# A change to a kernel

A Trainium2 kernel in Tile for eight cores. Each change is traced through the code before it is run; then its result is given, and at the end why.

## The inputs

From the reference program:

~~~python
kernel_name = 'mk_decoder_postln_d1_seqx_r4_727fcc'
~~~

The reference program's inputs, by name, type and shape, before any split over the cores:

~~~text
x: bfloat16 [8, 256, 256]
ctx_1024: bfloat16 [8, 256, 256]
L0_attn_Wqkv: bfloat16 [768, 256]
L0_attn_bqkv: bfloat16 [768]
L0_attn_Wo: bfloat16 [256, 256]
L0_attn_bo: bfloat16 [256]
L0_xattn_Wq: bfloat16 [256, 256]
L0_xattn_bq: bfloat16 [256]
L0_xattn_Wk: bfloat16 [256, 256]
L0_xattn_bk: bfloat16 [256]
L0_xattn_Wv: bfloat16 [256, 256]
L0_xattn_bv: bfloat16 [256]
L0_xattn_gamma: bfloat16 [256]
L0_xattn_beta: bfloat16 [256]
L0_ffn_w_router: bfloat16 [256, 8]
L0_ffn_wi: bfloat16 [8, 256, 1024]
L0_ffn_wo: bfloat16 [8, 1024, 256]
~~~

## The kernel

This version passes the check below.

~~~python
import numpy as np
import concourse.bass as bass
from concourse import mybir
BF = mybir.dt.bfloat16
F32 = mybir.dt.float32
I32 = mybir.dt.int32
U32 = mybir.dt.uint32
AF = mybir.ActivationFunctionType
ALU = mybir.AluOpType
AX = mybir.AxisListType
ALL8 = [list(range(8))]
CORES = ("core_a", "core_b", "hbm")
def input_shard_spec():
    return {
        "x": (CORES, None, None),
        "ctx_1024": (CORES, None, None),
        "L0_ffn_wi": (CORES, None, None),
        "L0_ffn_wo": (CORES, None, None),
    }
def kernel(tc, ins, outs):
    nc = tc.nc
    out = outs[0]
    with (
        tc.sbuf_pool(name="sb", bufs=1) as sb,
        tc.sbuf_pool(name="wk", bufs=4) as wk,
        tc.psum_pool(name="psc", bufs=1) as psc,
        tc.psum_pool(name="pst", bufs=4) as pst,
    ):
        def T(shape, dt, name):
            return sb.tile(shape, dt, name=name)
        def PS(shape, dt=F32):
            return pst.tile(shape, dt, name="ps", tag="ps")
        def bank(s, shape):
            return psc.tile(shape, F32, name="sc", tag="sc%d" % s)
        def mm(o, l, r, start, stop):
            nc.tensor.matmul(o, lhsT=l, rhs=r, start=start, stop=stop)
        def rows(ap):
            return ap.rearrange("(a p) f -> p a f", p=128)
        def load(eng, shape, name, src):
            t = T(shape, BF, name)
            eng.dma_start(out=t[:], in_=src)
            return t
        onesb = T([128, 256], BF, "onesb")
        nc.vector.memset(onesb[:], 1.0)
        brow = T([128, 5, 256], BF, "brow")
        nc.vector.memset(brow[:], 0.0)
        wq_src = ins["L0_attn_Wqkv"]
        x_n = load(nc.sync, [128, 2, 256], "x_n", rows(ins["x"][0]))
        wq_a = load(nc.scalar, [128, 2, 256], "wq_a", rows(wq_src[0:256, :]))
        wk_a = load(nc.sync, [128, 2, 256], "wk_a", rows(wq_src[256:512, :]))
        nc.scalar.preload_act_table_set("natural_log_exp_and_others")
        bcol = load(nc.sync, [128, 6], "bcol", ins["L0_attn_bqkv"].rearrange("(a p) -> p a", p=128))
        wv_a = load(nc.sync, [128, 2, 256], "wv_a", rows(wq_src[512:768, :]))
        c_n = load(nc.sync, [128, 2, 256], "c_n", rows(ins["ctx_1024"][0]))
        wx = {}
        nc.sync.dma_start(out=brow[0:1, 0, :], in_=ins["L0_attn_bqkv"][512:768].unsqueeze(0))
        nc.sync.dma_start(out=brow[0:1, 1, :], in_=ins["L0_xattn_bk"][:].unsqueeze(0))
        wx["k"] = load(nc.sync, [128, 2, 256], "wxk", rows(ins["L0_xattn_Wk"]))
        wx["v"] = load(nc.sync, [128, 2, 256], "wxv", rows(ins["L0_xattn_Wv"]))
        wo_a = load(nc.sync, [128, 2, 256], "wo_a", rows(ins["L0_attn_Wo"]))
        wx["q"] = load(nc.sync, [128, 2, 256], "wxq", rows(ins["L0_xattn_Wq"]))
        for i, k in ((2, "L0_xattn_bv"), (3, "L0_attn_bo"), (4, "L0_xattn_bq")):
            nc.sync.dma_start(out=brow[0:1, i, :], in_=ins[k][:].unsqueeze(0))
        bx = {k: brow[:, i, :] for i, k in enumerate(("sv", "k", "v", "o", "q"))}
        bqcol = load(nc.sync, [128, 2], "bqcol", ins["L0_xattn_bq"].rearrange("(a p) -> p a", p=128))
        gam = load(nc.sync, [128, 256], "gam", ins["L0_xattn_gamma"][:].partition_broadcast(128))
        bet = load(nc.sync, [128, 256], "bet", ins["L0_xattn_beta"][:].partition_broadcast(128))
        wr = load(nc.sync, [128, 2, 8], "wr", rows(ins["L0_ffn_w_router"]))
        wi = load(nc.sync, [128, 2, 1024], "wi", rows(ins["L0_ffn_wi"][0]))
        wo = load(nc.sync, [128, 8, 256], "wo", rows(ins["L0_ffn_wo"][0]))
        NEG = -1.0e30
        def sel(o, i, pattern, op, base, cm, fill=0.0):
            nc.gpsimd.affine_select(out=o, in_=i, pattern=pattern, compare_op=op, fill=fill, base=base, channel_multiplier=cm)
        zerob = T([128, 256], BF, "zerob")
        nc.vector.memset(zerob[:], 0.0)
        ident = T([128, 128], BF, "ident")
        sel(ident[:], onesb[:, 0:128], [[-1, 128]], ALU.is_equal, 0, 1)
        pi = T([128, 1], I32, "pi")
        nc.gpsimd.iota(pi[:], pattern=[[0, 1]], base=0, channel_multiplier=1)
        pb = T([128, 1], I32, "pb")
        nc.vector.tensor_single_scalar(out=pb[:], in_=pi[:], scalar=16, op=ALU.bitwise_and)
        mkE = T([128, 1], F32, "mkE")
        nc.vector.tensor_single_scalar(out=mkE[:], in_=pb[:], scalar=0.0, op=ALU.is_equal)
        mkO = T([128, 1], F32, "mkO")
        nc.vector.tensor_single_scalar(out=mkO[:], in_=pb[:], scalar=16.0, op=ALU.is_equal)
        ncau = T([128, 128], BF, "ncau")
        sel(ncau[:], zerob[:, 0:128], [[1, 128]], ALU.is_ge, 0, -1, NEG)
        nslf = T([128, 2, 2, 64], BF, "nslf")
        sel(nslf[:, 0, 0, :], zerob[:, 0:64], [[1, 64]], ALU.is_ge, 0, -1, NEG)
        nbnd = nslf[:, 0, 1, :]
        sel(nbnd, zerob[:, 0:64], [[-1, 64]], ALU.is_ge, -1, 1, NEG)
        sel(nbnd, nbnd, [[1, 64]], ALU.is_ge, 64, -1, NEG)
        nc.gpsimd.tensor_copy(out=nslf[:, 1, :, :], in_=nbnd.unsqueeze(1).to_broadcast([128, 2, 64]))
        va = T([128, 3, 16, 17], BF, "va")
        nc.gpsimd.memset(va[:, :, :, 16:17], 1.0)
        cva = T([128, 2, 16, 17], BF, "cva")
        nc.gpsimd.memset(cva[:, :, :, 16:17], 1.0)
        nhalf = T([128, 1], F32, "nhalf")
        nc.gpsimd.memset(nhalf[:], -0.5)
        epsb = T([128, 1], F32, "epsb")
        nc.gpsimd.memset(epsb[:], 1e-5)
        alow = T([128, 128], BF, "alow")
        negs = T([128, 128], BF, "negs")
        nc.gpsimd.memset(negs[:], -1.0)
        sel(alow[:], negs[:], [[-1, 128]], ALU.is_ge, -1, 1)
        iot = T([128, 160], BF, "iot")
        nc.gpsimd.iota(iot[:], pattern=[[1, 160]], base=1, channel_multiplier=0, allow_small_or_imprecise_dtypes=True)
        iot8 = T([128, 8], F32, "iot8")
        nc.gpsimd.iota(iot8[:], pattern=[[1, 8]], base=0, channel_multiplier=0, allow_small_or_imprecise_dtypes=True)
        scg = T([128, 32], F32, "scg")
        nc.gpsimd.memset(scg[:], 1.0)
        nc.gpsimd.memset(scg[:, 0:1], 0.0)
        nc.gpsimd.memset(scg[:, 16:17], 0.0)
        def evac(eng, o, i):
            if eng == "v":
                nc.vector.tensor_copy(out=o, in_=i)
            else:
                nc.scalar.copy(out=o, in_=i)
        def transp(dst, srcs, eng="v"):
            p = PS([128, len(srcs), 128], BF)
            for i, s in enumerate(srcs):
                nc.tensor.transpose(p[:, i, :], s, ident[:])
            evac(eng, dst, p[:])
        def blocks(t):
            return [t[:, a, b * 128:(b + 1) * 128] for b in range(2) for a in range(2)]
        def sq(t):
            return t[:].rearrange("p b (a t) -> p b a t", a=2)
        def proj_N(W, src, t0, bias=None):
            p = PS([128, 256])
            mm(p[:], src[:, 0, t0:t0 + 128], W[:, 0, :], True, False)
            mm(p[:], src[:, 1, t0:t0 + 128], W[:, 1, :], False, bias is None)
            if bias is not None:
                mm(p[:], onesb[:, 0:128], bias, False, True)
            return p
        def heads(ap):
            return ap.rearrange("p (h d) -> p h d", d=16)
        def warm(n, src):
            w = PS([128, 256])
            for i in range(n):
                mm(w[:], src[:, 0:128], src[:, 0:256], True, True)
        def tp(srcs):
            p = PS([128, len(srcs), 128], BF)
            for i, s in enumerate(srcs):
                nc.tensor.transpose(p[:, i, :], s, ident[:])
            return p
        def proj_t(W, src, t, cols, bias=None):
            n = cols.stop - cols.start
            p = PS([128, n])
            o = t * 128
            mm(p[:], W[:, 0, o:o + 128], src[:, 0, cols], True, False)
            mm(p[:], W[:, 1, o:o + 128], src[:, 1, cols], False, bias is None)
            if bias is not None:
                mm(p[:], bias[:, o:o + 128], onesb[:, 0:n], False, True)
            return p
        def drain(*gens):
            for g in gens:
                for _ in g:
                    pass
        def step(g, n=1):
            for _ in range(n):
                next(g, None)
        xT = T([128, 2, 256], BF, "xT")
        wqT = T([128, 2, 256], BF, "wqT")
        wkT = T([128, 2, 256], BF, "wkT")
        wvT = T([128, 2, 256], BF, "wvT")
        woT = T([128, 2, 256], BF, "woT")
        qT = T([128, 2, 256], BF, "qT")
        kE = T([128, 2, 256], BF, "kE")
        kO = T([128, 2, 256], BF, "kO")
        ALLT = slice(0, 256)
        KW = (0, 0, 64, 128)
        VW = (0, 0, 1, 2)
        pt = T([128, 4, 4, 2, 2, 64], BF, "pt")
        pc = T([128, 3, 4, 2, 2, 128], BF, "pc")
        hsel = T([128, 16, 128], BF, "hsel")
        mS = T([128, 2, 256], BF, "mS")
        mC = T([128, 2, 256], BF, "mC")
        def minus_max(o, h, mT, c0, n, stop):
            for i in range(2):
                mm(o, hsel[:, h, :], mT[:, i, c0:c0 + n], False, stop and i == 1)
        def self_mask(a, s):
            sc = bank(s, [128, 2, 2, 2, 64])
            m = nslf[:, a, :, :].unsqueeze(2).to_broadcast([128, 2, 4, 64])
            mm(sc[:].rearrange("p q t r c -> p q (t r) c"), ident[:], m, True, False)
            return sc
        def self_scores(a, s, sc, safe=False):
            r = slice(32 * s, 32 * s + 32)
            for t, par, q2 in [(t, par, q2) for t in range(2) for par in range(2) for q2 in range(2)]:
                qb = a * 2 + q2
                o = sc[:, q2, t, par, :]
                last = q2 + t + par == 3
                mm(o, (kE, kO)[par][r, t, KW[qb]:KW[qb] + 128], qT[r, t, qb * 64:qb * 64 + 64], False, last and not safe)
                if safe:
                    minus_max(o, t * 8 + s * 2 + par, mS, qb * 64, 64, last)
            nc.scalar.activation(out=pt[:, s, a * 2:a * 2 + 2, :, :, :], in_=sc[:], func=AF.Exp, scale=0.25)
        def cross_mask(ch, s):
            sc = bank(s, [128, 2, 2, 128])
            if ch != 1:
                mm(sc[:].rearrange("p t r c -> p (t r) c"), ident[:], ncau[:].unsqueeze(1).to_broadcast([128, 4, 128]), True, False)
            return sc
        def cross_scores(ch, s, sc, safe=False):
            kt, qt = ch // 2, (ch + 1) // 2
            r = slice(32 * s, 32 * s + 32)
            for t, par in [(t, par) for t in range(2) for par in range(2)]:
                last = ch == 1 or t + par == 2
                o = sc[:, t, par, :]
                mm(o, (ckE, ckO)[par][r, t, kt * 128:kt * 128 + 128], cqT[r, t, qt * 128:qt * 128 + 128], ch == 1, last and not safe)
                if safe:
                    minus_max(o, t * 8 + s * 2 + par, mC, qt * 128, 128, last)
            nc.scalar.activation(out=pc[:, ch, s, :, :, :], in_=sc[:], func=AF.Exp, scale=0.25)
        def stats_of(src):
            st = wk.tile([128, 6], F32, name="st")
            nc.vector.bn_stats(out=st[:], in_=src)
            mv = wk.tile([128, 2], F32, name="mv")
            nc.vector.bn_aggr(out=mv[:], in_=st[:])
            return mv
        def rstd_of(mv):
            rs = wk.tile([128, 1], F32, name="rs")
            nc.scalar.activation(out=rs[:], in_=mv[:, 1:2], func=AF.Ln, bias=epsb[:])
            nc.scalar.activation(out=rs[:], in_=rs[:], func=AF.Exp, scale=-0.5)
            return rs
        def normalize(dst, src, mv, rs):
            nc.vector.tensor_scalar(out=dst, in0=src, scalar1=mv[:, 0:1], scalar2=rs[:], op0=ALU.subtract, op1=ALU.mult)
        rzall = T([128, 4, 16], F32, "rzall")
        def weighted(dst, p, i):
            nc.vector.reciprocal(out=rzall[:, i, :], in_=p[:, :, 16])
            nc.vector.tensor_tensor(out=heads(dst), in0=p[:, :, 0:16], in1=rzall[:, i, :].unsqueeze(2).to_broadcast([128, 16, 16]), op=ALU.mult)
        def tp2(t, a):
            return tp([t[:, a, b * 128:(b + 1) * 128] for b in range(2)])
        y = T([128, 2, 256], BF, "y")
        yT = T([128, 2, 256], BF, "yT")
        x1 = T([128, 2, 256], BF, "x1")
        x1T = T([128, 2, 256], BF, "x1T")
        cqT = T([128, 2, 256], BF, "cqT")
        x1b = T([128, 2, 256], BF, "x1b")
        cq = T([128, 2, 256], BF, "cq")
        cT = T([128, 2, 256], BF, "cT")
        ckE = T([128, 2, 256], BF, "ckE")
        ckO = T([128, 2, 256], BF, "ckO")
        co = T([128, 2, 256], BF, "co")
        s2 = T([128, 2, 256], F32, "s2")
        x2 = T([128, 2, 256], BF, "x2")
        x2T = T([128, 2, 256], BF, "x2T")
        lg = T([128, 2, 8], F32, "lg")
        mx = T([128, 2, 8], F32, "mx")
        ix = T([128, 2, 8], U32, "ix")
        def self_tail(a, fill=lambda n, src: None):
            tk = slice(a * 128, a * 128 + 128)
            p = PS([128, 16, 17])
            for s in range(4):
                if s == 2:
                    yield
                for q2 in range(2):
                    qb = a * 2 + q2
                    for t in range(2):
                        for par in range(2):
                            h = t * 8 + s * 2 + par
                            mm(p[64 * q2:64 * q2 + 64, h, :], pt[:, s, qb, t, par, :], va[:, VW[qb], h, :], True, True)
            yield
            weighted(y[:, a, :], p, a)
            yield
            p = tp2(y, a)
            nc.vector.tensor_copy(out=yT[:, :, tk], in_=p[:])
            yield
            p = PS([128, 256])
            mm(p[:], ident[:], x_n[:, a, :], True, False)
            mm(p[:], onesb[:, 0:128], bx["o"], False, False)
            mm(p[:], yT[:, 0, tk], woT[:, 0, :], False, False)
            mm(p[:], yT[:, 1, tk], woT[:, 1, :], False, True)
            fill(2, xT[:, 0, :])
            yield
            mv = stats_of(p[:])
            rs = rstd_of(mv)
            yield
            normalize(x1[:, a, :], p[:], mv, rs)
            yield
            p = tp2(x1, a)
            nc.vector.tensor_copy(out=x1T[:, :, tk], in_=p[:])
            yield
            p0 = proj_t(wx["q"], x1T, 0, tk)
            p1 = proj_t(wx["q"], x1T, 1, tk)
            if a == 0:
                nc.scalar.activation(out=cqT[:, 0, tk], in_=p0[:], func=AF.Relu, bias=bqcol[:, 0:1])
            else:
                nc.vector.tensor_scalar(out=cqT[:, 0, tk], in0=p0[:], scalar1=bqcol[:, 0:1], scalar2=0.0, op0=ALU.add, op1=ALU.max)
            nc.vector.tensor_scalar(out=cqT[:, 1, tk], in0=p1[:], scalar1=bqcol[:, 1:2], scalar2=0.0, op0=ALU.add, op1=ALU.max)
            yield
        def cross_q(a):
            nc.gpsimd.tensor_tensor(out=x1b[:, a, :], in0=x1[:, a, :], in1=bet[:], op=ALU.add)
            p = proj_N(wx["q"], x1T, a * 128, bx["q"])
            nc.vector.tensor_scalar(out=cq[:, a, :], in0=p[:], scalar1=0.0, scalar2=None, op0=ALU.max)
        def cross_tail(a, fill=lambda n, src: None, other=iter(())):
            p = PS([128, 16, 17])
            for s in range(4):
                if s == 2:
                    yield
                for t in range(2):
                    for par in range(2):
                        h = t * 8 + s * 2 + par
                        for ch in ((0,), (2, 1))[a]:
                            mm(p[:, h, :], pc[:, ch, s, t, par, :], cva[:, ch // 2, h, :], ch != 1, ch != 2)
            yield
            weighted(co[:, a, :], p, 2 + a)
            nc.vector.tensor_tensor(out=co[:, a, :], in0=co[:, a, :], in1=cq[:, a, :], op=ALU.add)
            yield
            fill(12, co[:, a, :])
            mv = stats_of(co[:, a, :])
            rs = rstd_of(mv)
            step(other)
            nc.vector.scalar_tensor_tensor(out=s2[:, a, :], in0=co[:, a, :], scalar=mv[:, 0:1], in1=gam[:], op0=ALU.subtract, op1=ALU.mult)
            step(other)
            yield
            nc.vector.scalar_tensor_tensor(out=s2[:, a, :], in0=s2[:, a, :], scalar=rs[:], in1=x1b[:, a, :], op0=ALU.mult, op1=ALU.add)
            step(other)
            mv = stats_of(s2[:, a, :])
            rs = rstd_of(mv)
            step(other)
            yield
            normalize(x2[:, a, :], s2[:, a, :], mv, rs)
            yield
        def router(a):
            p = tp2(x2, a)
            nc.vector.tensor_copy(out=x2T[:, :, a * 128:a * 128 + 128], in_=p[:])
            yield
            p = PS([128, 8])
            for b in range(2):
                mm(p[:], x2T[:, b, a * 128:a * 128 + 128], wr[:, b, :], b == 0, b == 1)
            nc.vector.max_with_indices(out_max=mx[:, a, :], out_indices=ix[:, a, :], in_=p[:])
            nc.scalar.copy(out=lg[:, a, :], in_=p[:])
            yield
        def count_bad():
            f = rzall[:].rearrange("p i h -> p (i h)")
            cl = wk.tile([128, 64], F32, name="cl")
            nc.vector.tensor_scalar(out=cl[:], in0=f, scalar1=1e-25, scalar2=1e25, op0=ALU.max, op1=ALU.min)
            yield
            nc.vector.tensor_tensor(out=cl[:], in0=cl[:], in1=f, op=ALU.is_equal)
            yield
            bd = wk.tile([128, 1], F32, name="bd")
            nc.vector.tensor_reduce(out=bd[:], in_=cl[:], axis=AX.X, op=ALU.add)
            yield
            nc.vector.tensor_scalar(out=ix[:, 0, 7:8], in0=bd[:], scalar1=-1.0, scalar2=64.0, op0=ALU.mult, op1=ALU.add)
            yield
        x2all = T([128, 2, 8, 256], BF, "x2all")
        ixall = T([128, 8, 16], U32, "ixall")
        eid = T([128, 1], F32, "eid")
        M = T([128, 2, 2, 8], BF, "M")
        S = T([128, 32], F32, "S")
        Sc = T([128, 32], BF, "Sc")
        Pf = T([128, 2, 8], F32, "Pf")
        Pe = T([128, 16], BF, "Pe")
        Pall = T([128, 8, 16], BF, "Pall")
        disp = T([128, 16, 160], BF, "disp")
        einT = T([128, 2, 320], BF, "einT")
        hT = T([128, 8, 320], BF, "hT")
        eo = T([128, 2, 256], BF, "eo")
        eoR = T([64, 256], BF, "eoR")
        eoM = T([128, 2, 8, 256], BF, "eoM")
        eoRall = T([128, 4, 256], BF, "eoRall")
        lm = T([128, 2, 8], F32, "lm")
        pr_ = T([128, 2, 8], F32, "pr_")
        zs = T([128, 2], F32, "zs")
        gt = T([128, 2, 8], F32, "gt")
        Po = T([128, 8, 2], F32, "Po")
        cw = T([128, 2, 8, 160], BF, "cw")
        cwR = T([128, 2, 2, 8, 16], BF, "cwR")
        cwT = T([128, 2, 10, 128], BF, "cwT")
        o3 = T([128, 2, 256], BF, "o3")
        oall = T([128, 2, 8, 256], BF, "oall")
        badi = T([1, 1], I32, "badi")
        bsum = T([128, 1], F32, "bsum")
        bsb = T([128, 1], BF, "bsb")
        pidg = nc.gpsimd.partition_id()
        nc.gpsimd.tensor_copy(out=eid[:], in_=iot8[:, bass.ds(pidg, 1)])
        def exchanges():
            return tc.collective(
                replica_groups=ALL8,
                shared_outs=[t[:] for t in (x2all, ixall, Pall, eoM, eoRall, oall)],
                sems=9,
            )
        def sender(cc):
            nsem = iter(cc.sems)
            def bcast(dst, src, repeat="R p f -> S p R f", sizes=None):
                sem = next(nsem)
                inc = cc.remote_dma_broadcast_einops(dst, src, remote_sem=sem, repeat=repeat, sizes=sizes)
                cc.wait_inc(sem, inc, acquire=[dst])
            return bcast
        def moe(bcast, pid, pidt, first=False, fill=lambda n, src: None):
            bcast(ixall[:], ix[:].rearrange("p a k -> p (a k)"))
            bcast(x2all[:, 1, :, :], x2[:, 1, :])
            fill(12, x2[:, 1, :])
            nc.vector.tensor_tensor(out=lm[:], in0=lg[:], in1=mx[:, :, 0:1].to_broadcast([128, 2, 8]), op=ALU.subtract)
            nc.scalar.activation(out=pr_[:], in_=lm[:], func=AF.Exp)
            nc.vector.tensor_reduce(out=zs[:], in_=pr_[:], axis=AX.X, op=ALU.add)
            nc.vector.reciprocal(out=zs[:], in_=zs[:])
            nc.vector.tensor_tensor(out=gt[:], in0=pr_[:], in1=zs[:].unsqueeze(2).to_broadcast([128, 2, 8]), op=ALU.mult)
            nc.vector.tensor_scalar(out=M[:], in0=ixall[:].rearrange("p (g r) (a k) -> p g k r a", g=2, a=2)[:, :, 0:2, :, :], scalar1=eid[:], scalar2=None, op0=ALU.is_equal)
            Mf = M[:].rearrange("p g k j -> p (g k j)")
            nc.vector.tensor_tensor_scan(out=Sc[:], data0=scg[:], data1=Mf, initial=0.0, op0=ALU.mult, op1=ALU.add)
            p = PS([128, 32])
            mm(p[:], alow[:], Mf, True, False)
            mm(p[:], onesb[:, 0:128], Sc[:], False, True)
            fill(6, x2[:, 1, :])
            nc.vector.tensor_tensor(out=S[:], in0=p[:], in1=Mf, op=ALU.mult)
            Sv = S[:].rearrange("p (g k j) -> p g k j", g=2, k=2)
            nc.vector.tensor_tensor(out=Pf[:], in0=Sv[:, :, 0, :], in1=Sv[:, :, 1, :], op=ALU.add)
            nc.scalar.copy(out=Pe[:], in_=Pf[:].rearrange("p g j -> p (g j)"))
            bcast(Pall[:], Pe[:])
            order = (0, 2, 4, 6, 1, 3, 5, 7)
            for g in range(2):
                for n, j in enumerate(order):
                    d = disp[:, g * 8 + j, :]
                    if n == 3 or (n == 7 and g):
                        nc.scalar.activation(out=d, in_=iot[:], func=AF.Abs, scale=-1.0, bias=Pf[:, g, j:j + 1])
                        nc.scalar.activation(out=d, in_=d, func=AF.Relu, scale=-1.0, bias=1.0)
                    else:
                        nc.vector.tensor_scalar(out=d, in0=iot[:], scalar1=Pf[:, g, j:j + 1], scalar2=None, op0=ALU.is_equal)
            if first:
                nc.vector.tensor_reduce(out=bsum[:], in_=ixall[:, :, 7], axis=AX.X, op=ALU.add)
                nc.vector.tensor_scalar(out=bsb[:], in0=bsum[:], scalar1=0.0, scalar2=None, op0=ALU.is_gt)
            for g in range(2):
                p = [PS([128, 160]) for _ in range(2)]
                for n, j in enumerate(order):
                    r, a = g * 4 + j // 2, j % 2
                    for b in range(2):
                        mm(p[b][:], x2all[:, a, r, b * 128:b * 128 + 128], disp[:, g * 8 + j, :], n == 0, n == 7)
                for b in range(2):
                    evac("s" if b else "v", einT[:, b, g * 128:g * 128 + 128], p[b][:, 0:128])
                    evac("s" if b else "v", einT[:, b, 256 + g * 32:288 + g * 32], p[b][:, 128:160])
            nc.vector.tensor_copy(out=Po[:], in_=Pall[:, :, bass.ds(pid * 2, 2)])
            def weights(a):
                for e in range(8):
                    nc.vector.tensor_scalar(out=cw[:, a, e, :], in0=iot[:], scalar1=Po[:, e, a:a + 1], scalar2=gt[:, a, e:e + 1], op0=ALU.is_equal, op1=ALU.mult)
                    if e % 4 == 3:
                        yield
                nc.vector.tensor_copy(out=cwR[:, a, :, :, :], in_=cw[:, a, :, 128:160].rearrange("p e (i q) -> p i e q", i=2))
                yield
            def turn(a, half):
                p = PS([128, 5, 128], BF)
                for i in range(5):
                    k = half * 5 + i
                    s = cw[:, a, k, 0:128] if k < 8 else cwR[:, a, k - 8, :, :].rearrange("p e q -> p (e q)")
                    nc.tensor.transpose(p[:, i, :], s, ident[:])
                evac("s", cwT[:, a, half * 5:half * 5 + 5, :], p[:])
            w = [weights(a) for a in range(2)]
            for f in range(8):
                p = bank(f % 4, [128, 320])
                for b in range(2):
                    mm(p[:], wi[:, b, f * 128:f * 128 + 128], einT[:, b, :], b == 0, b == 1)
                h_f = hT[:, f, :]
                if f not in (1, 3, 6):
                    nc.scalar.activation(out=h_f, in_=p[:], func=AF.Relu)
                else:
                    nc.vector.tensor_scalar(out=h_f, in0=p[:], scalar1=0.0, scalar2=None, op0=ALU.max)
            if first:
                p = PS([1, 1])
                mm(p[:], bsb[:], onesb[:, 0:1], True, True)
                nc.vector.tensor_copy(out=badi[:], in_=p[:])
            drain(w[0])
            for c in range(3):
                n = (128, 128, 64)[c]
                p = PS([n, 256])
                for f in range(8):
                    mm(p[:], hT[:, f, c * 128:c * 128 + n], wo[:, f, :], f == 0, f == 7)
                evac("s", (eo[:, 0, :], eo[:, 1, :], eoR[:])[c], p[:])
                if c < 2:
                    bcast(eoM[:, c, :, :], eo[:, c, :])
                else:
                    bcast(eoRall[:], eoR[:], "R (x p) f -> S (R p) x f", {"x": 4, "p": 16})
            drain(w[1])
            turn(0, 0)
            turn(0, 1)
            p3 = [bank(a, [128, 256]) for a in range(2)]
            for a in range(2):
                mm(p3[a][:], ident[:], x2[:, a, :], True, False)
            turn(1, 0)
            turn(1, 1)
            fill(4, x2[:, 1, :])
            o_v = out.rearrange("r (a p) f -> a p r f", p=128)
            grp = pidt // 4
            for a in range(2):
                for e in range(8):
                    mm(p3[a][:], cwT[:, a, e, :], eoM[:, bass.ds(grp, 1), e, :].rearrange("p g f -> p (g f)"), False, False)
                for i in range(2):
                    mm(p3[a][:], cwT[:, a, 8 + i, :], eoRall[:, bass.ds(grp * 2 + i, 1), :].rearrange("p g f -> p (g f)"), False, i == 1)
            for a in range(2):
                mv = stats_of(p3[a][:])
                rs = rstd_of(mv)
                normalize(o3[:, a, :], p3[a][:], mv, rs)
                bcast(oall[:, a, :, :], o3[:, a, :])
                nc.sync.dma_start(out=o_v[a], in_=oall[:, a, :, :])
        pid = nc.vector.partition_id()
        pidt = nc.tensor.partition_id()
        ENG = mybir.EngineType
        with exchanges() as cc, tc.manual_schedule(engines={ENG.PE, ENG.Activation, ENG.DVE}):
            bcast = sender(cc)
            warm(13, onesb)
            p = tp(blocks(x_n))
            evac("v", sq(xT), p[:])
            p = tp(blocks(wq_a))
            evac("s", sq(wqT), p[:])
            p = tp(blocks(wk_a))
            evac("v", sq(wkT), p[:])
            q0, q1 = [proj_t(wqT, xT, t, ALLT) for t in range(2)]
            k0, k1 = [proj_t(wkT, xT, t, ALLT) for t in range(2)]
            nc.scalar.activation(out=qT[:, 0, :], in_=q0[:], func=AF.Identity, bias=bcol[:, 0:1])
            nc.vector.tensor_scalar(out=qT[:, 1, :], in0=q1[:], scalar1=bcol[:, 1:2], scalar2=None, op0=ALU.add)
            nc.vector.tensor_scalar(out=kE[:, 0, :], in0=k0[:], scalar1=mkE[:], scalar2=None, op0=ALU.mult)
            nc.vector.tensor_scalar(out=kO[:, 0, :], in0=k0[:], scalar1=mkO[:], scalar2=None, op0=ALU.mult)
            nc.scalar.activation(out=kE[:, 1, :], in_=k1[:], func=AF.Copy, scale=mkE[:])
            nc.scalar.activation(out=kO[:, 1, :], in_=k1[:], func=AF.Copy, scale=mkO[:])
            sc = [self_mask(0, s) for s in range(4)]
            p = tp(blocks(wv_a))
            evac("v", sq(wvT), p[:])
            for s in range(4):
                self_scores(0, s, sc[s])
            p = tp(blocks(c_n))
            evac("v", sq(cT), p[:])
            def self_v(i):
                p = proj_N(wvT, xT, 64 * i, bx["sv"])
                evac("v", va[:, i, :, 0:16], heads(p[:]))
            self_v(0)
            self_v(1)
            sc = [self_mask(1, 0)]
            self_v(2)
            sc += [self_mask(1, 1)]
            for s in range(2):
                self_scores(1, s, sc[s])
            t0, t1 = self_tail(0, warm), self_tail(1, warm)
            step(t0)
            p = tp(blocks(wo_a))
            evac("v", sq(woT), p[:])
            sc += [self_mask(1, s) for s in range(2, 4)]
            for s in range(2, 4):
                self_scores(1, s, sc[s])
            def ctx_k(t):
                p = proj_t(wx["k"], cT, t, ALLT, bx["k"])
                nc.scalar.activation(out=ckE[:, t, :], in_=p[:], func=AF.Relu, scale=mkE[:])
                nc.scalar.activation(out=ckO[:, t, :], in_=p[:], func=AF.Relu, scale=mkO[:])
            def ctx_v(i):
                p = proj_N(wx["v"], cT, i * 128, bx["v"])
                nc.vector.tensor_scalar(out=cva[:, i, :, 0:16], in0=heads(p[:]), scalar1=0.0, scalar2=None, op0=ALU.max)
            step(t0, 2)
            step(t1)
            ctx_k(0)
            step(t0)
            step(t1, 2)
            step(t0)
            step(t1)
            step(t0)
            step(t1)
            ctx_k(1)
            step(t0)
            step(t1)
            step(t0)
            sc = [cross_mask(0, s) for s in range(2)]
            step(t1)
            step(t0)
            sc += [cross_mask(0, s) for s in range(2, 4)]
            for s in range(4):
                cross_scores(0, s, sc[s])
            step(t1)
            sc = [cross_mask(2, 0)]
            step(t1)
            for i in range(2):
                ctx_v(i)
            sc += [cross_mask(2, s) for s in range(1, 4)]
            cb = count_bad()
            c0, c1 = cross_tail(0), cross_tail(1, warm, cb)
            for s in range(4):
                cross_scores(2, s, sc[s])
            cross_q(0)
            step(c0, 3)
            sc = [cross_mask(1, s) for s in range(4)]
            cross_scores(1, 0, sc[0])
            step(c0)
            for s in range(1, 4):
                cross_scores(1, s, sc[s])
            warm(4, xT[:, 0, :])
            cross_q(1)
            step(c1)
            warm(2, xT[:, 0, :])
            step(c0)
            step(c1)
            warm(6, xT[:, 0, :])
            step(c0)
            bcast(x2all[:, 0, :, :], x2[:, 0, :])
            r0, r1 = router(0), router(1)
            step(c1)
            step(r0)
            step(c1)
            step(r0)
            drain(c1, r1)
            moe(bcast, pid, pidt, True, warm)
        bad = nc.values_load(badi[0:1, 0:1])
        with tc.If(bad > 0):
            nc.gpsimd.memset(hsel[:], 1.0)
            nc.vector.memset(mS[:], 0.0)
            nc.vector.memset(mC[:], 0.0)
            sel(hsel[:], hsel[:], [[-1, 16], [0, 128]], ALU.is_equal, 0, 1)
            mq = T([128, 2, 2, 256], BF, "mq")
            for a in range(2):
                sel(mq[:, 0, a, :], zerob[:], [[-1, 256]], ALU.is_ge, a * 128, 1, NEG)
                nc.gpsimd.tensor_copy(out=mq[:, 1, a, :], in_=mq[:, 0, a, :])
                sel(mq[:, 0, a, :], mq[:, 0, a, :], [[1, 256]], ALU.is_ge, 63 - a * 128, -1, NEG)
            def row_max(a, q, kk, mask, mT):
                m = wk.tile([128, 16], F32, name="m")
                for t, s, par in [(t, s, par) for t in range(2) for s in range(4) for par in range(2)]:
                    h = t * 8 + s * 2 + par
                    r = slice(32 * s, 32 * s + 32)
                    p = PS([128, 256])
                    mm(p[:], ident[:], mask, True, False)
                    mm(p[:], q[r, t, a * 128:a * 128 + 128], kk[par][r, t, :], False, True)
                    nc.vector.tensor_reduce(out=m[:, h:h + 1], in_=p[:], axis=AX.X, op=ALU.max)
                nc.vector.tensor_scalar(out=m[:], in0=m[:], scalar1=-1.0, scalar2=None, op0=ALU.mult)
                hl = wk.tile([128, 2, 16], BF, name="hl")
                nc.vector.tensor_copy(out=hl[:, 0, :], in_=m[:])
                nc.vector.tensor_tensor(out=hl[:, 1, :], in0=m[:], in1=hl[:, 0, :], op=ALU.subtract)
                p = PS([16, 2, 128], BF)
                for i in range(2):
                    nc.tensor.transpose(p[:, i, :], hl[:, i, :], ident[:])
                nc.vector.tensor_copy(out=mT[0:16, :, a * 128:a * 128 + 128], in_=p[:])
            with exchanges() as cc:
                bcast = sender(cc)
                for a in range(2):
                    row_max(a, qT, (kE, kO), mq[:, 0, a, :], mS)
                    for s in range(4):
                        self_scores(a, s, self_mask(a, s), True)
                    drain(self_tail(a))
                    cross_q(a)
                for a in range(2):
                    row_max(a, cqT, (ckE, ckO), mq[:, 1, a, :], mC)
                for ch in range(3):
                    for s in range(4):
                        cross_scores(ch, s, cross_mask(ch, s), True)
                for a in range(2):
                    drain(cross_tail(a), router(a))
                bcast(x2all[:, 0, :, :], x2[:, 0, :])
                moe(bcast, pid, pidt)
~~~

## The check

Each version is built for the chip and then run in the instruction-level simulator with its race detector on. The run must end, and the outputs must be finite and agree with the reference within bounds. A version can fail by a data race, a semaphore race, a deadlock, NaN or inf, wrong values, a read of memory that it has not written, or a refusal by the build. The simulator fills memory that was never written with NaN and refuses most reads of bytes that still belong to an earlier tile. Tile gives a tile its slot at its first write; tiles of one tag take their slots in the order in which the code first writes them, while other ready work may be reordered; a deadlock over slots is found when the kernel is built.

## Change 1, to the kernel above

~~~diff
--- before.py
+++ after.py
@@ -303,7 +303,6 @@
             weighted(co[:, a, :], p, 2 + a)
             nc.vector.tensor_tensor(out=co[:, a, :], in0=co[:, a, :], in1=cq[:, a, :], op=ALU.add)
             yield
-            fill(12, co[:, a, :])
             mv = stats_of(co[:, a, :])
             rs = rstd_of(mv)
             step(other)
@@ -518,20 +517,6 @@
             def self_v(i):
                 p = proj_N(wvT, xT, 64 * i, bx["sv"])
                 evac("v", va[:, i, :, 0:16], heads(p[:]))
-            self_v(0)
-            self_v(1)
-            sc = [self_mask(1, 0)]
-            self_v(2)
-            sc += [self_mask(1, 1)]
-            for s in range(2):
-                self_scores(1, s, sc[s])
-            t0, t1 = self_tail(0, warm), self_tail(1, warm)
-            step(t0)
-            p = tp(blocks(wo_a))
-            evac("v", sq(woT), p[:])
-            sc += [self_mask(1, s) for s in range(2, 4)]
-            for s in range(2, 4):
-                self_scores(1, s, sc[s])
             def ctx_k(t):
                 p = proj_t(wx["k"], cT, t, ALLT, bx["k"])
                 nc.scalar.activation(out=ckE[:, t, :], in_=p[:], func=AF.Relu, scale=mkE[:])
@@ -539,56 +524,74 @@
             def ctx_v(i):
                 p = proj_N(wx["v"], cT, i * 128, bx["v"])
                 nc.vector.tensor_scalar(out=cva[:, i, :, 0:16], in0=heads(p[:]), scalar1=0.0, scalar2=None, op0=ALU.max)
-            step(t0, 2)
+            self_v(0)
+            self_v(1)
+            sc = [self_mask(1, s) for s in range(2)]
+            for s in range(2):
+                self_scores(1, s, sc[s])
+            sc += [self_mask(1, s) for s in range(2, 4)]
+            for s in range(2, 4):
+                self_scores(1, s, sc[s])
+            t0, t1 = self_tail(0, warm), self_tail(1, warm)
+            step(t0, 3)
+            p = tp(blocks(wo_a))
+            evac("v", sq(woT), p[:])
+            step(t1)
+            self_v(2)
+            step(t0)
+            step(t1)
+            step(t0)
+            step(t1)
+            step(t0)
             step(t1)
             ctx_k(0)
-            step(t0)
-            step(t1, 2)
-            step(t0)
-            step(t1)
-            step(t0)
-            step(t1)
-            ctx_k(1)
+            step(t1)
             step(t0)
             step(t1)
             step(t0)
             sc = [cross_mask(0, s) for s in range(2)]
-            step(t1)
             step(t0)
+            ctx_k(1)
             sc += [cross_mask(0, s) for s in range(2, 4)]
+            step(t1)
+            step(t1)
             for s in range(4):
                 cross_scores(0, s, sc[s])
             step(t1)
-            sc = [cross_mask(2, 0)]
-            step(t1)
             for i in range(2):
                 ctx_v(i)
-            sc += [cross_mask(2, s) for s in range(1, 4)]
-            cb = count_bad()
-            c0, c1 = cross_tail(0), cross_tail(1, warm, cb)
-            for s in range(4):
+            c0, c1 = cross_tail(0), cross_tail(1, warm, count_bad())
+            sc = [cross_mask(2, s) for s in range(2)]
+            cross_scores(2, 0, sc[0])
+            sc += [cross_mask(2, 2)]
+            cross_scores(2, 1, sc[1])
+            sc += [cross_mask(2, 3)]
+            for s in range(2, 4):
                 cross_scores(2, s, sc[s])
             cross_q(0)
             step(c0, 3)
             sc = [cross_mask(1, s) for s in range(4)]
-            cross_scores(1, 0, sc[0])
+            for s in range(2):
+                cross_scores(1, s, sc[s])
             step(c0)
-            for s in range(1, 4):
+            for s in range(2, 4):
                 cross_scores(1, s, sc[s])
             warm(4, xT[:, 0, :])
             cross_q(1)
             step(c1)
-            warm(2, xT[:, 0, :])
+            warm(4, xT[:, 0, :])
             step(c0)
             step(c1)
-            warm(6, xT[:, 0, :])
+            warm(4, xT[:, 0, :])
+            step(c1)
             step(c0)
             bcast(x2all[:, 0, :, :], x2[:, 0, :])
             r0, r1 = router(0), router(1)
-            step(c1)
+            warm(4, co[:, 1, :])
             step(r0)
             step(c1)
             step(r0)
+            warm(6, x2[:, 0, :])
             drain(c1, r1)
             moe(bcast, pid, pidt, True, warm)
         bad = nc.values_load(badi[0:1, 0:1])
~~~

### Trace

1. The diff, hunk by hunk.
 - `cross_tail`: drops `fill(12, co[:, a, :])`, which took one `ps` tile.
 - Second hunk: removes the block from `self_v(0)` to `self_scores(1, 3, ...)`, which is re-entered further down. It touches `va`, tags `sc0`..`sc3`, tag `ps`, `woT` and `pt`.
 - Third hunk: a new interleaving of `t0`, `t1`, `self_v(2)`, `ctx_k`, `cross_mask`, `cross_scores`, `ctx_v`, `c0`, `c1`, `r0`. It touches `va`, `yT`, `x1T`, `cqT`, `ckE`, `ckO`, `pc`, `co`, `ix`, `ps` and `sc*`.
 - The warm-ups change in count; new sources are `co[:, 1, :]` and `x2[:, 0, :]`.

2. Removed `fill`. `warm` writes a `ps` tile that nobody reads, and `co` is still read by `stats_of`. No wait is written by hand here, so none is orphaned. This closes.

3. Stages of `self_tail`, by yield: 1 = heads with s 0,1; 2 = s 2,3; 3 = `weighted`; 4 = `yT`; 5 = output projection and warm; 6 = statistics; 7 = `normalize`; 8 = `x1T`; 9 = `cqT`.
 - New steps of `t0`: 3, then three single steps before `ctx_k(0)`, then three more: 9.
 - New steps of `t1`: one before `self_v(2)`, three after it, one after `ctx_k(0)`, one more, then two after `ctx_k(1)` and its masks, and one after `cross_scores(0, ...)`: 9.
 - Both generators reach stage 9.

4. Can `ps` (4 slots) deadlock at build? PE, ACT and DVE keep code order in `manual_schedule`, so live tiles can be counted at each allocation.
 - `step(t0, 3)` allocates its head tile and reads it last in `weighted`: 0 live afterwards.
 - `tp(blocks(wo_a))` is evacuated at once.
 - `step(t1)` leaves 1 live. `self_v(2)` and t0 stage 4 use a transient second tile.
 - t0 stage 5 holds the projection: 2 live, 3 with `w`. t1 stage 3 frees its head tile.
 - t1 stage 5 brings 2 live again, 3 with `w`; t0 stage 7 frees one. Stage 9 of t0 takes two tiles beside one live: 3.
 - The peak is 3 of 4, so no cycle arises here.

5. Banks `sc0`..`sc3`.
 - `self_mask(1, 0..1)` follows `self_scores(0, 0..3)`, whose `activation` is the last reader.
 - `cross_mask(0, s)` follows `self_scores(1, s, ...)`.
 - `cross_mask(2, 2)` comes between scores, but bank 2 was last read by `cross_scores(0, 2, ...)`, already emitted.
 - `cross_mask(1, s)` issues no matmul, and follows all four `cross_scores(2, s, ...)`. Each bank has one tile live at a time. This closes.

6. `va`: who writes each window before it is read? `VW = (0, 0, 1, 2)`, and `self_tail` reads `va[:, VW[qb], h, :]` with `qb = a * 2 + q2`.
 - a=0: qb 0 and 1, window 0 both times. `self_v(0)` is earlier. Good.
 - a=1: qb 2 reads window 1, written by `self_v(1)`. Good.
 - a=1: qb 3 reads window 2, written only by `self_v(2)`: `evac("v", va[:, i, :, 0:16], heads(p[:]))` with i=2.

7. Could the first step of `t1` reach qb 3? The new order is `step(t1)` and then `self_v(2)`. The first step runs until `if s == 2: yield`.
 - s=0: q2=0 gives qb 2; q2=1 gives qb 3, t=0, par=0, h=0: `mm(p[64:128, 0, :], pt[:, 0, 3, 0, 0, :], va[:, 2, 0, :], True, True)`.
 - Middle trip, s=0, t=1, par=1: h=11-2=9, again `va[:, 2, 9, :]`.
 - Last trip, s=1, t=1, par=1: h=11, `va[:, 2, 11, :]`.
 - Heads 0 to 3 and 8 to 11 of window 2 are read, eight matmuls, all traced before `self_v(2)`.

8. Is there another writer of those bytes? The only earlier write to `va` is `nc.gpsimd.memset(va[:, :, :, 16:17], 1.0)`, which fills column 16 alone. `va` is in `sb` with `bufs=1`, and has no previous trip in this kernel. So columns 0 to 15 of window 2 were never written.
 - Does dependency tracking save it? The read comes first in code order, so the later `evac` is ordered after it as write-after-read. It cannot be moved ahead, and PE keeps code order as well. The read is early on every schedule and on every core.
 - `va[:, 2, ...]` in stage 2 of `t1` (s 2,3) falls after `self_v(2)` and is sound.

9. What follows: each row of the moving operand carries 16 unwritten bf16 values and one 1.0. The simulator holds NaN there, and `p[64:128, h, 0:16]` would take it. `weighted` multiplies it into `y[64:128, 1, :]`, then `yT` and `x1`. Column 16 stays finite, so `rzall` does not trip `count_bad`, and the repair branch would not be entered on that account.

10. The remaining places.
 - `woT` is evacuated before t0 stage 5.
 - `cross_scores(0, ...)` needs `ckE[:, 1]` and `cqT[:, 1, 0:128]`: `ctx_k(1)` and t0 stage 9 both come first.
 - `cross_scores(1, ...)` and `cross_scores(2, ...)` need `cqT` columns 128 to 255: t1 stage 9 comes first.
 - `warm(4, co[:, 1, :])` comes after c1 stage 3, the third `step(c1)`. `warm(6, x2[:, 0, :])` comes after c0 stage 6. Both are bf16, 256 wide, legal operands.

11. `ix[:, 0, 7:8]` is written by the fourth step of `count_bad`, and must come after `max_with_indices` in `r0`. c1 stage 4 takes two `step(other)`; the second `step(r0)` then writes `ix[:, 0, :]`; `drain(c1, r1)` runs c1 stage 5 with steps three and four. The flag still lands last, so this order is preserved.

12. Weighing: slots, banks, cross attention and the flag close. The certain fault is `step(t1)` ahead of `self_v(2)`: eight matmuls read `va[:, 2, h, 0:16]` with no writer before them. It is met early, and on every schedule. The forecast is a read of unwritten memory; the visible form may be the NaN with which the simulator fills it.

Verdict before the run: it reads memory that it has not written, or goes out of bounds (chance of passing: 3 in 100).

### Result

The version read memory that it had not written, or went out of bounds.

~~~text
concourse.bass_interp.WorkerFailure: Worker process crashed during simulation: 1 (exit code 1), 2 (exit code 1), 3 (exit code 1), 4 (exit code 1), 5 (exit code 1), 6 (exit code 1), 7 (exit code 1), 8 (exit code 1)
Worker 1 raised RuntimeError: Attempt to read data for sbuf tensor va_175 (id: 32) accessed memory that's partially uninitialized
(The other workers' errors are in this exception's `raised`, and on stderr.)
~~~

## Trying a fix

Steps 7 and 8 found this fault. The partially uninitialized tensor `va_175` is `va`: the `step(t1)` above `self_v(2)` reads window 2, whose columns 0 to 15 are unwritten. The repair must put `self_v(2)` before that step; no other printed consumer precedes its writer.

~~~diff
--- before.py
+++ after.py
@@ -537,6 +537,6 @@
             p = tp(blocks(wo_a))
             evac("v", sq(woT), p[:])
-            step(t1)
             self_v(2)
+            step(t1)
             step(t0)
             step(t1)
~~~

The `evac` of `self_v(2)` now precedes every read of `va[:, 2, ...]`, so stage 1 of `t1` waits for it. Its `ps` tile is taken with none live and is freed before the head tile of `t1`, so the peak stays at 3 of 4. Both tails still reach stage 9, and banks and flag order are untouched. A fault hidden behind the early stop remains possible, but a recount of the later steps finds none. Chance of passing: 93 in 100.

The patched version passed the check.

The patched version passed, so the simulator no longer finds an unwritten byte read and the outputs agree with the reference; it was not run on a chip. The swap cures the fault: every window is now filled before its first reader. It gives up only the placing of `self_v(2)` behind the first step of `t1`; the rest of the new interleaving stands. Calling `self_v(2)` right after `self_v(1)` would serve too.

## Why change 1 failed

The deciding rule comes from the check: the simulator refuses most reads of bytes that were never written, a matmul's read of its moving operand among them. Tile orders a write that comes later in the code after an earlier read, so it cannot supply the missing data. Before change 1, `self_v(2)` ran before `t1` was created, which protected these reads.

No version was run on a chip. By the code it would multiply whatever those SBUF bytes held into the attention output, so harm is expected there too.

The trace in hindsight. Step 7 decided it, by running the first step of `t1` to q2=1 and finding qb 3 ahead of `self_v(2)`; its eight matmuls and the heads 0 to 3 and 8 to 11 recount correctly.

Step 8 is false in "The only earlier write to `va` is": `self_v(0)` and `self_v(1)` also write `va` earlier, in windows 0 and 1. The `memset` is the only earlier write into window 2, so the conclusion holds.

The result settles that the read is refused outright, so the NaN path of step 9 was not reached. Step 9's "does not trip `count_bad`" was also not established: it follows only the self-attention rows of `rzall`, while `x1` also feeds `cqT` and through it the sums behind the cross-attention rows.

Step 1 is false in calling `co[:, 1, :]` a new warm-up source: the dropped `fill(12, co[:, a, :])` already used it in `c1`, and only `x2[:, 0, :]` is new; nothing rests on this.

The patched version passes with everything but the order of that pair unchanged, which agrees with the closings of steps 4, 5, 10 and 11 in the simulator.

To carry over. When a change re-interleaves generator steps with the calls that fill a shared tile, expand each step up to its `yield` and evaluate the index table (here `VW[qb]`), then check that every window it reads was written earlier in code order.
